# A change to a kernel

A Trainium2 kernel in raw Bass. Each change is traced through the code before it is run; then its result is given, and at the end why.

## The inputs

From the reference program:

~~~python
kernel_name = 'mk_macaron_d1_jaxref_r8_10a83b'
~~~

The reference program's inputs, by name, type and shape:

~~~text
L0_attn_x: float32 [16, 512, 128]
L0_attn_Wq: float32 [128, 128]
L0_attn_bq: float32 [128]
L0_attn_Wk: float32 [128, 128]
L0_attn_bk: float32 [128]
L0_attn_Wv: float32 [128, 128]
L0_attn_bv: float32 [128]
L0_attn_Wo: float32 [128, 128]
L0_attn_bo: float32 [128]
L0_attn_rel_emb: float32 [511, 8]
L0_ffn_ln_gamma: float32 [128]
L0_ffn_ln_beta: float32 [128]
L0_ffn_router_w: float32 [8, 128]
L0_ffn_gate_up_w: float32 [8, 768, 128]
L0_ffn_down_w: float32 [8, 128, 384]
L0_ffn_shared_gate_up_w: float32 [256, 128]
L0_ffn_shared_down_w: float32 [128, 128]
~~~

## The kernel

This version passes the check below. Parts that the changes do not touch are left out, as marked.

~~~python
from contextlib import ExitStack
import numpy as np
import concourse.bass as bass
from concourse import mybir
F32 = mybir.dt.float32
F32R = mybir.dt.float32r
BF16 = mybir.dt.bfloat16
I32 = mybir.dt.int32
U32 = mybir.dt.uint32
ALU = mybir.AluOpType
ACT = mybir.ActivationFunctionType
AX = mybir.AxisListType.X
P = 128
D = 128
B, L = 16, 512
TOK = B * L
NT = TOK // P
JT = L // P
NB = NT // JT
E, FF, SFF = 8, 384, 128
TOPK = 2
FC = FF // P
TR = 2 * P
REG = TOK + TR
ET = (TOPK * TOK) // TR + E - 1
DX = D + 1
NPAD = (TR // P) * E
SPARE = NPAD + (TR // P) * (ET - (TOPK * TOK) // TR)
EARLY = 4
NA = EARLY * TOPK * 8 * P // TR - E
JP = 2 * JT
H, HD = 16, 8
MAXLEN = 256
LN_EPS = 1e-5
A8 = 8
NQ = L // A8
GT = 16
NG = NQ // GT
RELW = L + NQ - 1
KEYS32 = L // 32
REC = 3 * L
RING = 3
NPAIR = 3
BANKS = 2 * NPAIR
NS = 4
AHEAD = 2
VAT = (5, 9, 13, 17)
XT = 14
NORM = (VAT[-1] - GT) // 2 + 2
class Sems:
    def __init__(self, nc, ctx, prefix):
        self.nc, self.ctx, self.prefix, self.made = nc, ctx, prefix, {}
    def __call__(self, name):
        if name not in self.made:
            self.made[name] = self.ctx.enter_context(self.nc.semaphore(f"{self.prefix}_{name}"))
        return self.made[name]
def wait(eng, *pairs):
    pairs = [(s, v) for s, v in pairs if not (isinstance(v, int) and v <= 0)]
    for _, v in pairs:
        if not isinstance(v, int):
            eng.compute_val(v)
    for s, v in pairs:
        eng.wait_ge(s, v)
class Step:
    def __init__(self, lap, r, u=4):
        self.i, self.r, self.u = lap, r, u
    def n(self, off=0):
        return self.i * self.u + (self.r + off)
    def slot(self, off=0, ring=4):
        return (self.r + off) % ring
    def lap(self, off=0, ring=4):
        return self.i * (self.u // ring) + (self.r + off) // ring
    def pairs(self, off):
        return self.i * 2 + ((self.r + off) // 2 + 1)
    def pair(self, off):
        return (self.r + off) // 2 % 2
    def on(self, off, count):
        return not isinstance(self.i, int) or 0 <= self.n(off) < count
def run_steps(eng, first, last, loop_from, loop_to, emit, u=4):
    for s in range(first, loop_from):
        emit(Step(s // u, s % u, u))
    with eng.Fori(loop_from // u, loop_to // u) as i:
        for r in range(u):
            emit(Step(i, r, u))
    for s in range(loop_to, last):
        emit(Step(s // u, s % u, u))
class Chain:
    def __init__(self, eng, sem, base=0):
        self.eng, self.sem, self.base, self.k = eng, sem, base, 0
    def __call__(self, ins):
        ins.then_inc(self.sem, 1)
        self.k += 1
    def hold(self, k=None):
        wait(self.eng, (self.sem, self.base + (self.k if k is None else k)))
def flat(ap):
    return ap.rearrange("p a b -> p (a b)")
def build(nc, T):
    with ExitStack() as top:
        def sb(ctx, name, shape, dt=F32):
            return ctx.enter_context(nc.sbuf_tensor(name, shape, dt))
        def ps(ctx, name, shape):
            return ctx.enter_context(nc.psum_tensor(name, shape, F32))
        def dram(name, shape):
            return nc.dram_tensor(name, shape, F32).ap()
        XR = sb(top, "residual", [P, NT, D])
# ... lines 106 to 114 left out
        K = dict(nc=nc, T=T, sb=sb, ps=ps, XR=XR, ident=ident, mhalf=mhalf, eps=eps, gam=gam, bet=bet, xd=xd, yd=yd,
                 rec=rec, otd=otd)
        for name, shape, dt in (("rT", [P, E], F32), ("w8", [P, E], F32), ("erow", [P, E], F32), ("sgT", [P, SFF], F32),
# ... lines 118 to 121 left out
                                ("wv", [P, D], F32), ("bq", [P, 1], F32), ("bk", [P, 1], F32), ("bv", [P, 1], F32),
                                ("relw", [P, RELW], F32), ("mask", [P, A8], F32), ("maskp", [P, A8], F32),
                                ("sel", [P, P], F32)):
            K[name] = sb(top, "c_" + name, shape, dt)
        K["batch0"] = sb(top, "c_batch0", [P, 7 * L])
        K["KT0"] = K["batch0"][:, 0:2 * L].rearrange("p (c n) -> p c n", c=2)
        K["QA0"], K["QB0"] = (K["batch0"][:, k * L:(k + 2) * L].rearrange("p (c a t) -> p c a t", c=2, a=A8) for k in (2, 4))
        K["VT0"] = K["batch0"][:, 6 * L:]
        K["Os"] = [sb(top, f"c_Os{q}", [P, L]) for q in range(4)]
        K["s_os"] = [top.enter_context(nc.semaphore(f"attn_in{q}")) for q in range(4)]
        K["s_in0"] = top.enter_context(nc.semaphore("qkv_in0"))
# ... lines 133 to 135 left out
def ffn(K, tag, last):
    nc, sb = K["nc"], K["sb"]
    with ExitStack() as c:
        R = dict(
            DD=sb(c, tag + "_pdiff", [P, NT]),
# ... lines 141 to 150 left out
def route(K, tag, R, add_attention):
    nc, T, sb, ps, XR, ident, gam, bet, mhalf, eps, xd, yd = (
        K[k] for k in ("nc", "T", "sb", "ps", "XR", "ident", "gam", "bet", "mhalf", "eps", "xd", "yd"))
# ... lines 154 to 158 left out
    NS = TR // P
    XR8, YR, FAR = 8, 16, 4
    WCH = E * 2 * FF // NB
    NR = 8
    with ExitStack() as c:
# ... lines 164 to 168 left out
        mv = sb(c, tag + "_mv", [P, NT, 2])
        rs = sb(c, tag + "_rs", [P, NT])
        vf = sb(c, tag + "_vf", [P, JP])
        half = sb(c, tag + "_half", [P, JP], I32)
# ... lines 173 to 180 left out
        M = [sb(c, f"{tag}_M{q}", [P, JP, E], BF16) for q in range(2)]
# ... lines 182 to 191 left out
        to = [sb(c, f"{xtag}_to{q}", [P, NS], U32) for q in range(YR)]
# ... lines 193 to 209 left out
        S = Sems(nc, c, tag)
# ... lines 211 to 217 left out
        if add_attention:
            s_os = K["s_os"]
            s_o, s_oa = S("oproj"), S("oadded")
        else:
            s_xa = [S(f"x_in{q}") for q in range(3)]
            s_late, s_w0 = S("late"), S("w_first")
        SX = Sems(nc, c, xtag)
# ... lines 225 to 228 left out
        KA, KC, KD, KE, KR = 8, JT, 18, 8, 12
        NW0, NW, NLATE = 4, 10, 11 + 2 * A8
        SC = 16 * TOPK * JT
        PAIRS = NB // 2
        pads = T["pads"].bitcast(F32)
        def tokens(k):
            return slice(JT * k, JT * k + JT)
        def pad(eng, e):
            row = eng.value_load(row0[0:1, e:e + 1], min_val=0, max_val=E * REG - TR)
            eng.dma_start(xd[bass.ds(row, TR), :], pads[TR * e:TR * e + TR, :]).then_inc(s_x, 16)
        def expert(eng, s, off):
            return eng.value_load(tab[0:1, 0, bass.ds(s.n(off), 1)], min_val=0, max_val=E - 1)
        block = c.enter_context(nc.Block())
        @block.sync
        def _(sp):
            def load_weights(k):
                wait(sp, (s_lo, k - 1))
                sp.dma_start(Wf[k % 2][:], T["WguT"][:, WCH * k:WCH * k + WCH]).then_inc(s_wf[k % 2], 16)
            def load_attention(k):
                wait(sp, (s_o, k - 3))
                sp.dma_start(Os[k % 4][:], K["otd"][k:k + 1, :, :].rearrange("a p n -> (a p) n")).then_inc(s_os[k % 4], 16)
            def load_late():
                for k, t in (("wo", "WoT"), ("bob", "bo"), ("wq", "WqT"), ("wk", "WkT"), ("wv", "WvT"), ("bq", "bq"),
                             ("bk", "bk"), ("bv", "bv"), ("mask", "maska"), ("maskp", "maskp"), ("sel", "sumsel")):
                    sp.dma_start(K[k][:], T[t]).then_inc(s_late, 16)
                for a in range(A8):
                    off = L - 1 - (NQ - 1) - NQ * a
                    for p0 in (a * HD, 64 + a * HD):
                        sp.dma_start(K["relw"][p0:p0 + HD, :], T["relT"][:, off:off + RELW]).then_inc(s_late, 16)
            def load_rows(s):
                q = s.slot()
                row = sp.value_load(tab[0:1, 1, bass.ds(s.n(), 1)], min_val=0, max_val=(E * REG + (SPARE - NPAD) * P) // TR - 1)
                wait(sp, (s_tx, s.n(1 - XR8)), (s_to, s.n(1 - XR8)), (s_ld[q], 16 * s.lap()))
                sp.dma_start(Xs[s.slot(0, XR8)], xd[bass.ds(row * TR, TR), :].rearrange("(g p) d -> p g d", p=P)
                             ).then_inc(s_ld[q], 16)
            if first:
                xv = T["x"].rearrange("(n p) d -> p n d", p=P)
                sp.dma_start(XR[:, 0:8, :], xv[:, 0:8, :]).then_inc(s_xa[0], 16)
                for k in range(2):
                    load_weights(k)
                sp.dma_start(XR[:, 8:24, :], xv[:, 8:24, :]).then_inc(s_xa[1], 16)
                sp.wait_ge(s_w, 16 * NW)
                sp.dma_start(XR[:, 24:64, :], xv[:, 24:64, :]).then_inc(s_xa[2], 16)
            else:
                for k in range(2):
                    load_weights(k)
            sp.dma_start(Wd[:], T["WdT"]).then_inc(s_wd, 16)
            for k in range(2, NB):
                load_weights(k)
                if first and k == NB // 2:
                    load_late()
                if add_attention and k + 2 < NB:
                    load_attention(k + 2)
            sp.wait_ge(s_tab, 2)
            for q in range(4):
                sp.wait_ge(s_sc[q], SC * (2 * EARLY // 4))
            for n in range(XR8):
                load_rows(Step(0, n, XR8))
            sp.dma_start(xd[E * REG:, :], pads[NPAD * P:, :]).then_inc(s_x, 16)
            sp.wait_ge(s_row, 1)
            for e in range(E):
                pad(sp, e)
            sp.wait_ge(s_wd, 16)
            if first:
                sp.wait_ge(s_late, 16 * NLATE)
            run_steps(sp, XR8, NA, XR8, NA, load_rows, XR8)
            sp.wait_ge(s_tab, 4)
            sp.wait_ge(s_x, 16 * (E + 1))
            for q in range(4):
                sp.wait_ge(s_sc[q], SC * (NB // 4))
            run_steps(sp, NA, ET, NA, ET // XR8 * XR8, load_rows, XR8)
        @block.gpsimd
        def _(pool):
            if first:
                pool.wait_ge(s_w, 16 * NW)
            for p in range(PAIRS):
                steps = (2 * p, 2 * p + 1)
                for s in steps:
                    wait(pool, (s_sc[s % 4], SC * (s // 4)))
                    for k in range(TOPK):
                        nc.gpsimd.tensor_copy(n0[k][s % NR][:, :, D].bitcast(U32), tid[:, k, tokens(s)]).then_inc(s_id, 1)
                wait(pool, (s_E, KE * (p + 1)))
                for s in steps:
                    wait(pool, (s_nb, s + 1), (s_id, TOPK * (s + 1)))
                    for j in range(JT):
                        for k in range(TOPK):
                            t = JT * s + j
                            pool.indirect_dma_start(xd, bass.IndirectOffsetOnAxis(idx[:, k, t:t + 1], 0),
                                                    n0[k][s % NR][:, j, :], None).then_inc(s_sc[s % 4], 16)
            for q in range(4):
                pool.wait_ge(s_sc[q], SC * (NB // 4))
            for n in range(ET):
                q, y = n % 4, n % YR
                wait(pool, (s_to, n + 1), (s_y, n + 1), (s_st[q], 16 * NS * (n // 4)))
                for g in range(NS):
                    pool.indirect_dma_start(yd, bass.IndirectOffsetOnAxis(to[y][:, g:g + 1], 0), Ys[y][:, g, :],
                                            None).then_inc(s_st[q], 16)
            for q in range(4):
                pool.wait_ge(s_st[q], 16 * NS * ((ET - q + 3) // 4))
        @block.vector
        def _(dve):
# ... lines 330 to 334 left out
            def bc(col):
                return col.unsqueeze(2).broadcast_to([P, JP, E])
            def residual(s):
                return XR[:, tokens(s), :]
            def add_attn(s):
                wait(dve, (s_o, s + 1))
                tt(residual(s), residual(s), psE[:], ALU.add).then_inc(s_oa, 1)
            def stats(s):
                if add_attention:
                    wait(dve, (s_oa, s + 1))
                elif s in (0, 2, 6):
                    dve.wait_ge(s_xa[(0, 2, 6).index(s)], 16)
                wait(dve, (s_A, KA * (s - 1)))
                for j in range(JT):
                    nc.vector.bn_stats(st[s % 2][:, j, :], XR[:, JT * s + j, :]).then_inc(s_A, 1)
            def aggr(s, j):
                wait(dve, (s_A, KA * s + JT))
                nc.vector.bn_aggr(mv[:, JT * s + j, :], st[s % 2][:, j, :]).then_inc(s_A, 1)
            def refine(p, i):
                ch = Chain(dve, s_rs, KR * p + i)
# ... lines 355 to 371 left out
            def normalize(s):
                wait(dve, (s_rs, KR * (s // 2 + 1)), (s_sc[s % 4], SC * ((s - NR) // 4 + 1)))
                for j in range(JT):
                    t = JT * s + j
                    ts(n0[0][s % NR][:, j, 0:D], XR[:, t, :], mv[:, t, 0:1], rs[:, t:t + 1], ALU.subtract, ALU.mult
                       ).then_inc(s_C, 1)
            def hidden(s):
                wait(dve, (s_sg, s + 1), (s_dn, s - 1))
                tt(h[s % 2][:], psU[:], sg[s % 2][:], ALU.mult).then_inc(s_h, 1)
            def shared(s):
                wait(dve, (s_dn, s + 1))
                stt(out=residual(s), in0=psY[:], scalar=0.5, in1=residual(s), op0=ALU.mult, op1=ALU.add
                    ).then_inc(s_add, 1)
            def low(s):
                w = slice(WCH * s, WCH * s + WCH)
                wait(dve, (s_hi, s + 1))
                tt(Wl[:, w], Wf[s % 2][:], Wh[:, w].bitcast(F32), ALU.subtract).then_inc(s_lo, 1)
# ... lines 389 to 406 left out
                def between():
                    if 0 < p and p + 1 < PAIRS and at[0] < KR:
                        refine(p + 1, at[0])
                        at[0] += 1
# ... lines 411 to 447 left out
            def counted(base):
                cv(tt(cnt[:], run[:], erow[:], ALU.subtract))
                cv.hold()
                cv(ts(ti[:, 0, :], cnt[:], float(base), None, ALU.add))
                cv.hold()
                cv(ts(ti[:, 1, :], ti[:, 0, :], TR.bit_length() - 1, None, ALU.logical_shift_right))
                cv.hold()
                cv(copy(tf[:], ti[:, 1, :]))
            def upto(of):
                cv.hold()
                cv(tt(m[:], lower[:], of[:].unsqueeze(1).broadcast_to([P, E, E]), ALU.mult))
                cv.hold()
                cv(reduce_sum(incl[:], m[:], AX))
            def reached(n):
                cv.hold()
                cv(tt(cm[:, 0:n, :], tau[:, 0:n].unsqueeze(2).broadcast_to([1, n, E]),
                      incl[0:1, :].unsqueeze(1).broadcast_to([1, n, E]), ALU.is_ge))
                cv.hold()
                cv(reduce_sum(tv[:, 0, 0:n], cm[:, 0:n, :], AX))
            def weighted(n, by):
                cv.hold()
                cv(tt(cm[:, 0:n, :], cm[:, 0:n, :], by[0:1, :].unsqueeze(1).broadcast_to([1, n, E]), ALU.mult))
                cv.hold()
                cv(reduce_sum(tv[:, 1, 0:n], cm[:, 0:n, :], AX))
# ... lines 472 to 526 left out
            def split(s, off):
                q, t = s.slot(off, 2), s.slot(off, YR)
                e = expert(dve, s, off)
                wait(dve, (s_xf, s.n(off + 1)), (x_gu, s.n(off - 1)))
                copy(Xh[q][:], Xf[q]).then_inc(s_hl, 1)
                copy(Th[q][:], Wh[:, bass.ds(e * (2 * FF), 2 * FF)].bitcast(F32)).then_inc(s_hl, 1)
                wait(dve, (s_hl, 3 * s.n(off) + 1))
                tt(Xl[q][:], Xf[q], Xh[q][:].bitcast(F32), ALU.subtract).then_inc(s_hl, 1)
                wait(dve, (s_ld[s.slot(off)], 16 * (s.lap(off) + 1)), (s_st[s.slot(off)], 16 * NS * s.lap(off - 12)))
                copy(to[t][:], Xs[s.slot(off, XR8)][:, :, D].bitcast(U32)).then_inc(s_to, 1)
            def tile(s):
# ... lines 538 to 544 left out
                if s.on(0, ET):
                    q = s.slot(0, 2)
                    wait(dve, (x_sg, 2 * s.n() + 1), (x_dn, s.n(-1)))
                    if isinstance(s.i, int) and s.n() == 0:
                        wait(dve, (s_h, NB), (s_dn, NB))
                    tt(xh[q][:, 0:2, :], psGU[q][2], xsg[q][:, 0:2, :], ALU.mult).then_inc(x_h, 1)
                    wait(dve, (x_sg, 2 * s.n(1)))
                    tt(xh[q][:, 2, :], psGU[q][1][:, 1, :], xsg[q][:, 2, :], ALU.mult).then_inc(x_h, 1)
            if first:
                cv(nc.vector.memset(zero[:], 0.0))
# ... lines 555 to 573 left out
            def next_stats(s, k):
                if add_attention:
                    add_attn(s)
                stats(s)
                low(k)
                for j in range(JT):
                    aggr(s, j)
            def best(p, ch):
                lg = psL[:, 0:JP * E].rearrange("p (j e) -> p j e", e=E)
                wait(dve, (s_lg, 2 * p + 2))
                ch(reduce_max(v[:, 0, :], lg, AX))
                if p > 0:
                    shared(2 * p - 1)
                ch.hold()
                ch(tt(z[:], lg, bc(v[:, 0, :]), ALU.subtract))
# ... lines 589 to 640 left out
        def _(act):
# ... lines 642 to 648 left out
            def transposed(s):
                wait(act, (s_tp, s + 1), (s_gu, s - 1))
                nc.scalar.activation(nT[s % 2][:], psT[s % 2][:], ACT.Identity, bias=bet[:], scale=gam[:]).then_inc(s_nT, 1)
            def high(s):
                act.wait_ge(s_wf[s % 2], 16 * (s // 2 + 1))
                nc.scalar.activation(Wh[:, WCH * s:WCH * s + WCH], Wf[s % 2][:], ACT.Copy).then_inc(s_hi, 1)
            def copy_rows(s):
                act.wait_ge(s_C, KC * (s + 1))
                nc.scalar.activation(n0[1][s % NR][:, :, 0:D], n0[0][s % NR][:, :, 0:D], ACT.Copy).then_inc(s_nb, 1)
            def gate(s):
                wait(act, (s_gu, s + 1), (s_h, s - 1))
                nc.scalar.activation(sg[s % 2][:], psG[:], ACT.Silu).then_inc(s_sg, 1)
# ... lines 661 to 676 left out
            def xf(s, off):
                wait(act, (s_tx, s.n(off + 1)), (s_hl, 3 * s.n(off - 1)))
                nc.scalar.activation(Xf[s.slot(off, 2)], bank[0][:, 0:TR], ACT.Identity, bias=bet[:], scale=gam[:]
                                     ).then_inc(s_xf, 1)
            def weights(s, off):
                e = expert(act, s, off)
                nc.scalar.activation(Tl[s.slot(off, 2)][:], Wl[:, bass.ds(e * (2 * FF), 2 * FF)].bitcast(F32),
                                     ACT.Copy).then_inc(s_wl, 1)
            xf(Step(0, 0, XR8), 0)
            act.wait_ge(s_tab, 2)
# ... lines 687 to 691 left out
            def emit(s):
                if s.on(1, ET):
                    xf(s, 1)
                if s.on(0, ET):
                    q = s.slot(0, 2)
                    wait(act, (x_gu, s.n(1)), (x_h, 2 * s.n(-1)))
                    nc.scalar.activation(xsg[q][:, 0:2, :], psGU[q][0], ACT.Silu).then_inc(x_sg, 1)
                    nc.scalar.activation(xsg[q][:, 2, :], psGU[q][1][:, 0, :], ACT.Silu).then_inc(x_sg, 1)
                if s.on(2, ET):
                    weights(s, 2)
# ... lines 702 to 708 left out
        def _(pe):
            def keep_busy(count):
                for _ in range(count):
                    nc.tensor.matmul(psL[:, P:L], zero[:, 0:P], zero[:], start=True, stop=True, skip_group_check=True)
# ... lines 713 to 716 left out
            def transposes(s):
                wait(pe, (s_C, KC * (s + 1)), (s_nT, s - 1))
                for j in range(JT):
                    t = nc.tensor.transpose(psT[s % 2][:, j * P:(j + 1) * P], n0[0][s % NR][:, j, 0:D], ident[:])
                t.then_inc(s_tp, 1)
            def logits(s):
                wait(pe, (s_nT, s + 1), (s_D, KD * (s // 2 - 1) + 2 if s >= 2 else 0))
                for j in range(JT):
                    at = (s % 2 * JT + j) * E
                    t = nc.tensor.matmul(psL[:, at:at + E], nT[s % 2][:, j * P:(j + 1) * P], rT[:],
                                         start=True, stop=True)
                t.then_inc(s_lg, 1)
            def gate_up(s):
                wait(pe, (s_sg, s), (s_h, s))
                nc.tensor.matmul(psG[:], sgT[:], nT[s % 2][:], start=True, stop=True)
                nc.tensor.matmul(psU[:], suT[:], nT[s % 2][:], start=True, stop=True).then_inc(s_gu, 1)
            def down(s):
                wait(pe, (s_h, s + 1), (s_add, s))
                for j in range(JT):
                    t = nc.tensor.matmul(psY[:, j, :], h[s % 2][:, j * P:(j + 1) * P], sdT[:], start=True, stop=True)
                t.then_inc(s_dn, 1)
            def ranks(p):
                mk = M[p % 2]
                if p == 0 and first:
                    pe.wait_ge(s_v, 3)
                wait(pe, (s_D, KD * (p + 1)), (s_E, KE * p))
                nc.tensor.matmul(psR[:, 0:JP * E], trib[:], flat(mk[:]), start=True, stop=False, skip_group_check=True)
                for j in range(JP):
                    r = nc.tensor.matmul(psR[:, (j + 1) * E:(JP + 1) * E], onesb[:],
                                         mk[:, j:j + 1, :].broadcast_to([P, JP - j, E]), start=False,
                                         stop=j == JP - 1, skip_group_check=True)
                r.then_inc(s_rk, 1)
            def oproj(s):
                wait(pe, (s_os[s % 4], 16 * (s // 4 + 1)), (s_oa, s))
                for j in range(JT):
                    t = nc.tensor.matmul(psE[:, j, :], Os[s % 4][:, j * P:(j + 1) * P], wo[:], start=True, stop=True)
                t.then_inc(s_o, 1)
            def tx(s, off):
                q = s.slot(off)
                wait(pe, (s_ld[q], 16 * (s.lap(off) + 1)), (s_xf, s.n(off)))
                if isinstance(s.i, int) and s.n(off) == 0:
                    pe.wait_ge(s_nT, NB)
                for g in range(NS):
                    m = nc.tensor.transpose(psX[:, g, :], Xs[s.slot(off, XR8)][:, g, 0:D], ident[:])
                m.then_inc(s_tx, 1)
            def wait_busy(p):
                wait(pe, (s_D, KD * p + 2))
                keep_busy(8)
                wait(pe, (s_ex, p + 1))
                keep_busy(8)
                wait(pe, (s_D, KD * p + 10))
                keep_busy(8)
# ... lines 769 to 771 left out
            for p in range(PAIRS):
# ... lines 773 to 791 left out
                down(a)
                if more and a + 4 < NB:
                    oproj(a + 4)
                keep_busy(10)
# ... lines 796 to 799 left out
            def emit(s):
                if s.on(1, ET):
                    tx(s, 1)
                if s.on(0, ET):
                    q = s.slot(0, 2)
                    if isinstance(s.i, int) and s.n() == 1:
                        wait(pe, (s_sg, NB), (s_h, NB))
                        if add_attention:
# ... lines 808 to 817 left out
                if s.on(-1, ET):
                    q = s.slot(-1, 2)
                    e = expert(pe, s, -1)
                    if isinstance(s.i, int) and s.n() == 1:
                        pe.wait_ge(s_add, NB)
                    wait(pe, (x_h, 2 * s.n()), (s_y, s.n(-1)))
                    for k in range(FC):
                        w = Wd[:, bass.ds(e * FC + k, 1), :].rearrange("p o n -> p (o n)")
                        for g in range(NS):
                            m = nc.tensor.matmul(xY[:, g, :], xh[q][:, k, g * P:(g + 1) * P], w,
                                                 start=k == 0 and g == 0, stop=k == FC - 1 and g == NS - 1,
                                                 skip_group_check=True)
                    m.then_inc(x_dn, 1)
# ... lines 831 to 834 left out
def load_batch(sp, K, b, tiles, sem, which):
    KT, QA, QB, VT = tiles
    rec = K["rec"]
    def halves(at):
        return rec[b, :, at:at + L].rearrange("(c p) n -> p c n", c=2)
    qa = QA[:].rearrange("p c a t -> p c (a t)")
    qb = QB[:].rearrange("p c h t -> p (c h) t")
    for k in which:
# ... lines 843 to 846 left out
        elif k == 3:
            sp.dma_start(qa[64:128, :, 0:L - 1], halves(0)[:, :, 1:L]).then_inc(sem, 16)
        elif k < 4 + 2 * A8:
            a = (k - 4) // 2
            p0 = a * HD
# ... lines 852 to 858 left out
def combine(K, tag, R, last):
    nc, T, sb, ps, XR, ident, mhalf, eps, yd, rec = (
        K[k] for k in ("nc", "T", "sb", "ps", "XR", "ident", "mhalf", "eps", "yd", "rec"))
    G1, G2 = R["G1"], R["G2"]
    tag = tag + "c"
    with ExitStack() as c:
        Y = [sb(c, f"{tag}_Y{q}", [P, TOPK, JT, D]) for q in range(4)]
        S = Sems(nc, c, tag)
# ... lines 867 to 869 left out
        KC, KA = 2 * JT, 2 * JT
        if not last:
# ... lines 872 to 877 left out
            ve = sb(c, tag + "_ve", [P, JT])
            rs = [sb(c, f"{tag}_rs{q}", [P, JT]) for q in range(4)]
            xn = [sb(c, f"{tag}_xn{q}", [P, JT, D]) for q in range(2)]
            xT = sb(c, tag + "_xT", [P, L])
# ... lines 882 to 888 left out
        def _(sp):
            yv = yd[0:TOPK * TOK, :].rearrange("(k n p) d -> p k n d", k=TOPK, p=P)
            def load(s, off):
                q = s.slot(off)
                wait(sp, (s_cb, KC * s.n(off - 3)))
                for k in range(TOPK):
                    sp.dma_start(Y[q][:, k, :, :], yv[:, k, bass.ds(JT * s.n(off), JT), :]).then_inc(s_ga[q], 16)
            for k in range(2):
                load(Step(0, k), 0)
            def emit(s):
                if s.on(2, NB):
                    load(s, 2)
                if last and s.on(-1, NB):
                    wait(sp, (s_cb, KC * s.n()))
                    ov = T["out"].rearrange("(n p) d -> p n d", p=P)[:, bass.ds(JT * s.n(-1), JT), :]
                    sp.dma_start(ov, XR[:, bass.ds(JT * s.n(-1), JT), :]).then_inc(s_st[s.slot(-1)], 16)
                if not last and s.on(-3, NB):
                    q, b = s.slot(-3), s.n(-3)
                    wait(sp, (s_f, 3 * s.n(-2)), (s_r, s.n(-2)))
                    sp.dma_start(rec[bass.ds(b, 1), :, :].rearrange("a p n -> (a p) n"), rc[q][:]
                                 ).then_inc(s_st[q], 16)
            run_steps(sp, 0, NB - 4, 4, NB - 4, emit)
            for n in range(NB - 4, NB + 3):
                emit(Step(n // 4, n % 4))
                if not last and n < NB:
                    if n == NB - 4:
                        sp.wait_ge(s_st[0], 16)
                    load_batch(sp, K, 0, (K["KT0"], K["QA0"], K["QB0"], K["VT0"]), K["s_in0"], range(n % 4, 21, 4))
            for q in range(4):
                sp.wait_ge(s_st[q], 16 * (NB // 4))
        @block.gpsimd
        def _(pool):
            if last:
                return
            def emit(s):
                if s.on(-1, NB):
                    q = s.slot(-1)
                    wait(pool, (s_A, KA * s.n()))
                    nc.gpsimd.tensor_tensor(ve[:], mv[q][:, :, 1], eps[:], ALU.add).then_inc(s_rs, 1)
                    wait(pool, (s_rs, 2 * s.n(-1) + 1), (s_C, JT * s.n(-3)))
                    nc.gpsimd.tensor_tensor(rs[q][:], ve[:], mhalf[:], ALU.pow).then_inc(s_rs, 1)
            run_steps(pool, 0, NB + 1, 4, NB, emit)
        @block.vector
        def _(dve):
            def emit(s):
                if s.on(-1, NB):
                    q = s.slot(-1)
                    wait(dve, (s_ga[q], 16 * TOPK * (s.lap(-1) + 1)))
                    for k, gate in ((0, G1), (1, G2)):
                        for j in range(JT):
                            t = JT * s.n(-1) + j
                            x = XR[:, bass.ds(t, 1), :].rearrange("p o d -> p (o d)")
                            nc.vector.scalar_tensor_tensor(out=x, in0=Y[q][:, k, j, :], scalar=gate[:, bass.ds(t, 1)],
                                                           in1=x, op0=ALU.mult, op1=ALU.add).then_inc(s_cb, 1)
                        wait(dve, (s_cb, KC * s.n(-1) + JT * (k + 1)))
                if last:
                    return
                if s.on(-1, NB):
                    wait(dve, (s_A, KA * s.n(-1)))
                if s.on(-2, NB):
                    q = s.slot(-2)
                    wait(dve, (s_rs, 2 * s.n(-1)), (s_tp, s.n(-3)))
                    for j in range(JT):
                        nc.vector.tensor_scalar(xn[s.slot(-2, 2)][:, j, :],
                                                flat(XR[:, bass.ds(JT * s.n(-2) + j, 1), :]),
                                                mv[q][:, j, 0:1], rs[q][:, j:j + 1], ALU.subtract, ALU.mult
                                                ).then_inc(s_C, 1)
                if s.on(-1, NB):
                    for j in range(JT):
                        nc.vector.bn_stats(st[:, j, :], flat(XR[:, bass.ds(JT * s.n(-1) + j, 1), :])).then_inc(s_A, 1)
                    wait(dve, (s_A, KA * s.n(-1) + JT))
                if s.on(-3, NB):
                    q, q2 = s.slot(-3), s.slot(-3, 2)
                    wait(dve, (s_f, 3 * s.n(-2)), (s_st[q], 16 * s.lap(-3)))
                    nc.vector.transpose(rc[q][:, 2 * L:3 * L], Vf[q2][:]).then_inc(s_r, 1)
                if s.on(-1, NB):
                    for j in range(JT):
                        nc.vector.bn_aggr(mv[s.slot(-1)][:, j, :], st[:, j, :]).then_inc(s_A, 1)
            run_steps(dve, 0, NB + 3, 8, NB, emit)
        if last:
            return
        @block.scalar
        def _(act):
            nc.scalar.activation(bks[:], bk[:], ACT.Copy, scale=isq).then_inc(s_bk, 1)
            act.wait_ge(s_bk, 1)
            def emit(s):
                if s.on(-2, NB):
                    q2 = s.slot(-2, 2)
                    wait(act, (s_tp, s.n(-1)), (s_mm, 3 * s.n(-2)))
                    nc.scalar.activation(xT[:], psT[:], ACT.Copy).then_inc(s_xT, 1)
                    q = s.slot(-2)
                    wait(act, (s_r, s.n(-3)), (s_st[q], 16 * s.lap(-2)))
                    r = rc[q]
                    for n, (dst, bias, scale) in enumerate(((r[:, 0:L], bq, 1.0), (r[:, L:2 * L], bks, isq),
                                                            (Vf[q2][:], bv, 1.0))):
                        wait(act, (s_mm, 3 * s.n(-2) + n + 1))
                        nc.scalar.activation(dst, psQ[n][:], ACT.Identity, bias=bias[:], scale=scale
                                             ).then_inc(s_f, 1)
            run_steps(act, 0, NB + 2, 4, NB, emit)
        @block.tensor
        def _(pe):
            def emit(s):
                if s.on(-2, NB):
                    wait(pe, (s_C, JT * s.n(-1)), (s_xT, s.n(-2)))
                    for j in range(JT):
                        m = nc.tensor.transpose(psT[:, j * P:(j + 1) * P], xn[s.slot(-2, 2)][:, j, :], ident[:])
                    m.then_inc(s_tp, 1)
                    wait(pe, (s_xT, s.n(-1)), (s_f, 3 * s.n(-2)))
                    for n, w in enumerate((wq, wk, wv)):
                        nc.tensor.matmul(psQ[n][:], w[:], xT[:], start=True, stop=True).then_inc(s_mm, 1)
            run_steps(pe, 0, NB + 2, 4, NB, emit)
def attention(K):
    nc, T, sb, ps, rec, otd = (K[k] for k in ("nc", "T", "sb", "ps", "rec", "otd"))
    with ExitStack() as c:
        R, mask, maskp, sel, bob, XR = (K[k] for k in ("relw", "mask", "maskp", "sel", "bob", "XR"))
        KT = [K["KT0"]] + [sb(c, f"keys{s}", [P, 2, L]) for s in range(1, RING)]
        QA = [K["QA0"]] + [sb(c, f"queries_by_head{s}", [P, 2, A8, NQ]) for s in range(1, RING)]
        QB = [K["QB0"]] + [sb(c, f"queries_by_row{s}", [P, 2, A8, NQ]) for s in range(1, RING)]
        VT = [K["VT0"]] + [sb(c, f"values{s}", [P, L]) for s in range(1, RING)]
        SK = [sb(c, f"stat_keys{s}", [P, 2, A8, A8]) for s in range(NS)]
        SR = [sb(c, f"stat_rel{s}", [P, 2, A8, A8]) for s in range(NS)]
        nmx = [sb(c, f"neg_max{s}", [P, 2]) for s in range(NPAIR)]
        Pr = [sb(c, f"probs{s}", [P, 2, L]) for s in range(NPAIR)]
        PT = [sb(c, f"probs_T{s}", [P, KEYS32, GT, 4, A8]) for s in range(2)]
        W = [sb(c, f"values_diag{s}", [P, 4, KEYS32, 4, HD]) for s in range(2)]
        rs = sb(c, "row_sum", [P, 2, GT])
        rr = sb(c, "row_recip", [P, 2, GT])
        X = [sb(c, f"recip_spread{s}", [P, GT, A8]) for s in range(2)]
        ri = sb(c, "recip_out", [P, GT, A8])
        OT = [sb(c, f"attn_out{s}", [P, A8, NQ]) for s in range(RING)]
        psS = [ps(c, f"ps_scores{s}", [P, 2, L]) for s in range(NPAIR)]
        psV = [ps(c, f"ps_values{s}", [P, 2, GT, A8]) for s in range(2)]
        S = Sems(nc, c, "att")
        (s_ex, s_qk, s_sc, s_mx, s_p, s_tr, s_wz, s_we, s_pv, s_rr, s_x, s_ri, s_o) = (
            S(x) for x in ("expanded", "qk", "scores", "max", "probs", "transposed", "wzero",
                           "wexp", "pv", "recip", "spread", "recip_out", "out"))
        s_ot = S("out_st")
        s_in = [K["s_in0"]] + [S(f"qkv_in{s}") for s in range(1, RING)]
        NIN = 16 * (2 * A8 + 5)
        block = c.enter_context(nc.Block())
        @block.sync
        def _(sp):
            def load(b):
                q = b % RING
                load_batch(sp, K, b, (KT[q], QA[q], QB[q], VT[q]), s_in[q], range(2 * A8 + 5))
            for b in range(1, RING):
                load(b)
            for b in range(1, B + 1):
                q = (b - 1) % RING
                sp.wait_ge(s_o, b * NG)
                sp.dma_start(otd[b - 1], OT[q][:].rearrange("p a t -> p (a t)")).then_inc(s_ot, 16)
                sp.wait_ge(s_ot, 16 * b)
                if b == B - 4:
                    for k in range(4):
                        sp.dma_start(K["Os"][k][:], otd[k]).then_inc(K["s_os"][k], 16)
                if b + 2 < B:
                    sp.wait_ge(s_sc, b * NQ)
                    sp.wait_ge(s_ex, b * NQ)
                    sp.wait_ge(s_we, 4 * b)
                    load(b + 2)
        @block.gpsimd
        def _(pool):
            mk = mask[:].unsqueeze(2).broadcast_to([P, A8, A8]).unsqueeze(1).broadcast_to([P, 2, A8, A8])
            mr = mask[:].unsqueeze(1).broadcast_to([P, A8, A8]).unsqueeze(1).broadcast_to([P, 2, A8, A8])
            mq = maskp[:].unsqueeze(1).broadcast_to([P, GT, A8])
            def spread(G):
                pool.wait_ge(s_rr, G + 1)
                wait(pool, (s_pv, G - 1))
                nc.gpsimd.tensor_tensor(X[G % 2][:], rr[:, G % 2, :].unsqueeze(2).broadcast_to([P, GT, A8]), mq, ALU.mult
                                        ).then_inc(s_x, 1)
            for b in range(B):
                q = b % RING
                pool.wait_ge(s_in[q], NIN * (b // RING + 1))
                for t in range(0, NQ, 2):
                    u = (b * NQ + t) // 2
                    if u >= NS:
                        pool.wait_ge(s_sc, 2 * (u - NS) + 2)
                    qk = QA[q][:, :, :, t].unsqueeze(2).broadcast_to([P, 2, A8, A8])
                    nc.gpsimd.tensor_tensor(SK[u % NS][:], qk, mk, ALU.mult).then_inc(s_ex, 1)
                    qr = QB[q][:, :, :, t].unsqueeze(3).broadcast_to([P, 2, A8, A8])
                    nc.gpsimd.tensor_tensor(SR[u % NS][:], qr, mr, ALU.mult).then_inc(s_ex, 1)
                    G = (b * NQ + t) // GT - 1
                    if t % GT == XT and G >= 0:
                        spread(G)
                    if t == NQ // 2:
                        x = XR[:, JT * b:JT * b + JT, :]
                        nc.gpsimd.tensor_tensor(x, x, bob[:].unsqueeze(1).broadcast_to([P, JT, D]), ALU.add)
            spread(B * NG - 1)
        @block.tensor
        def _(pe):
            def values(G, part):
                if part == 0:
                    pe.wait_ge(s_tr, (G + 1) * (GT // 2))
                    wait(pe, (s_o, G - 1))
                    pe.wait_ge(s_we, 4 * (G // NG + 1))
                each = KEYS32 // len(VAT)
                w = W[G // NG % 2]
                for r in range(part * each, (part + 1) * each):
                    for hh in range(4):
                        nc.tensor.matmul(psV[G % 2][32 * hh:32 * hh + 32, 0, :, :].rearrange("p t a -> p (t a)"),
                                         w[:, hh, r, :, :].rearrange("p k d -> p (k d)"), PT[G % 2][:, r, :, hh, :],
                                         start=(r == 0), stop=(r == KEYS32 - 1))
                if part == len(VAT) - 1:
                    pe.wait_ge(s_x, G + 1)
                    for hh in range(4):
                        m = nc.tensor.matmul(psV[G % 2][32 * hh:32 * hh + 32, 1, :, :].rearrange("p t a -> p (t a)"),
                                             sel[:, 32 * hh:32 * hh + 32],
                                             X[G % 2][:].rearrange("p t a -> p (t a)"), start=True, stop=True)
                    m.then_inc(s_pv, 1)
            def keys_part(n, h):
                b, q = n // NQ, n // NQ % RING
                if h == 0:
                    if n % NQ == 0:
                        pe.wait_ge(s_in[q], NIN * (b // RING + 1))
                    if n % 2 == 0:
                        pe.wait_ge(s_ex, n + 2)
                    wait(pe, (s_p, n - BANKS + 1))
                out = psS[n // 2 % NPAIR][64 * h:64 * h + 64, n % 2, :]
                p = slice(64 * (n % 2), 64 * (n % 2) + 64)
# ... lines 1108 to 1111 left out
            def rel_part(n, h):
                w0 = NQ - 1 - n % NQ
                if h == 0:
                    pe.wait_ge(s_qk, n + 1)
                out = psS[n // 2 % NPAIR][64 * h:64 * h + 64, n % 2, :]
                p = slice(64 - 64 * (n % 2), 128 - 64 * (n % 2))
                m = nc.tensor.matmul(out, SR[n // 2 % NS][p, h, :, :].rearrange("p h a -> p (h a)"),
                                     R[p, w0:w0 + L], start=False, stop=True)
                if h == 1:
                    m.then_inc(s_sc, 1)
# ... lines 1122 to 1124 left out
            for n in range(B * NQ):
# ... lines 1126 to 1129 left out
                        keys_part(n + AHEAD, h)
                    if n % 2 == 0:
                        rel_part(n, h)
                for part, at in enumerate(VAT):
                    if (n - at) % GT == 0 and (n - at) // GT >= 1:
                        values((n - at) // GT - 1, part)
            for G in range(B * NG - 2, B * NG):
                for part, at in enumerate(VAT):
                    if (G + 1) * GT + at >= B * NQ:
                        values(G, part)
        @block.vector
        def _(dve):
            for w in W:
                nc.vector.memset(w[:], 0.0).then_inc(s_wz, 1)
            def transpose(U):
                G, pair = U // (GT // 2), U % (GT // 2)
                dve.wait_ge(s_p, 2 * U + 2)
                if pair == 0:
                    wait(dve, (s_pv, G - 1))
                nc.vector.transpose(PT[G % 2][:, :, 2 * pair:2 * pair + 2, :, :].rearrange("p r i h a -> p r (i h a)"),
                                    Pr[U % NPAIR][:].rearrange("p i (r x) -> p r i x", x=32)).then_inc(s_tr, 1)
            def recip(G):
                dve.wait_ge(s_p, GT * (G + 1))
                nc.vector.reciprocal(rr[:, G % 2, :], rs[:, G % 2, :]).then_inc(s_rr, 1)
            def norm(G):
                b, g = G // NG, G % NG
                dve.wait_ge(s_ri, G + 1)
                nc.vector.tensor_tensor(OT[b % RING][:, :, g * GT:(g + 1) * GT].rearrange("p a t -> p t a"), psV[G % 2][:, 0, :, :],
                                        ri[:], ALU.mult).then_inc(s_o, 1)
            for U in range(B * NQ // 2):
                G, pair = U // (GT // 2) - 1, U % (GT // 2)
                dve.wait_ge(s_sc, 2 * U + 2)
                wait(dve, (s_p, 2 * U + 2 - BANKS))
                nc.vector.reduce_max(nmx[U % NPAIR][:], psS[U % NPAIR][:], AX, negate=True).then_inc(s_mx, 1)
                if U >= 1:
                    transpose(U - 1)
                if pair == 0 and G >= 0:
                    recip(G)
                if pair == NORM and G >= 1:
                    norm(G - 1)
            transpose(B * NQ // 2 - 1)
            recip(B * NG - 1)
            norm(B * NG - 2)
            norm(B * NG - 1)
        @block.scalar
        def _(act):
            def spread_out(G):
                wait(act, (s_o, G))
                act.wait_ge(s_pv, G + 1)
                nc.scalar.activation(ri[:], psV[G % 2][:, 1, :, :], ACT.Copy).then_inc(s_ri, 1)
            for n in range(B * NQ):
                b, U, G, tt = n // NQ, n // 2, n // GT, n % GT
                s = U % NPAIR
                if n % 2 == 0:
                    act.wait_ge(s_mx, U + 1)
                    wait(act, (s_tr, U + 1 - NPAIR))
                if tt == 0:
                    wait(act, (s_rr, G - 1))
                nc.scalar.activation(Pr[s][:, n % 2, :], psS[s][:, n % 2, :], ACT.Exp, bias=nmx[s][:, n % 2:n % 2 + 1],
                                     accum_out=rs[:, G % 2, tt:tt + 1]).then_inc(s_p, 1)
                if tt == 2 * NORM - 2 and G >= 2:
                    spread_out(G - 2)
                k = n % NQ
                if 0 <= k < 4:
                    q = b % RING
                    act.wait_ge(s_wz, 2)
                    wait(act, (s_pv, (b - 1) * NG))
                    act.wait_ge(s_in[q], NIN * (b // RING + 1))
                    p = slice(32 * k, 32 * k + 32)
                    src = VT[q][p, :].rearrange("p (r hh d) -> p hh r d", hh=4, d=HD)
                    nc.scalar.activation(W[b % 2][p, :, :, k, :], src, ACT.Copy).then_inc(s_we, 1)
            spread_out(B * NG - 2)
            spread_out(B * NG - 1)
_F = np.float32
def kernel(**inputs):
    import concourse.bacc as _bacc
    from concourse.bass_utils import run_bass_kernel_spmd as _run
    a = {k[3:]: np.asarray(v) for k, v in inputs.items()}
    gu, dn = a["ffn_gate_up_w"], a["ffn_down_w"]
    sgu, sdn = a["ffn_shared_gate_up_w"], a["ffn_shared_down_w"]
    rel = a["attn_rel_emb"]
    rel = np.concatenate([rel[MAXLEN - 1:], rel, np.repeat(rel[-1:], L - 1 - (MAXLEN - 1), axis=0)])
    arrays = {
        "x": a["attn_x"].reshape(TOK, D),
        "ident": np.eye(P, dtype=_F),
        "w8": np.broadcast_to(np.arange(E, 0, -1, dtype=_F), (P, E)),
        "maska": np.concatenate([np.kron(np.eye(A8, dtype=_F), np.ones((HD, 1), _F))] * 2),
        "maskp": np.tile(np.eye(A8, dtype=_F), (H, 1)),
        "sumsel": np.einsum("kK,hH,ad->khaHKd", np.eye(4, dtype=_F), np.eye(4, dtype=_F), np.ones((A8, HD), _F)).reshape(P, P),
        "gamma": a["ffn_ln_gamma"].reshape(D, 1),
        "beta": a["ffn_ln_beta"].reshape(D, 1),
# ... lines 1221 to 1240 left out
    T = {k[3:]: nc.dram_tensor(k, v.shape, U32 if v.dtype == np.uint32 else F32, kind="ExternalInput").ap()
         for k, v in arrays.items()}
    T["out"] = nc.dram_tensor("out", (TOK, D), F32, kind="ExternalOutput").ap()
# ... lines 1244 to 1247 left out
~~~

## The check

Each version is built for the chip and then run in the instruction-level simulator with its race detector on. The run must end, and the outputs must be finite and agree with the reference within bounds. A version can fail by a data race, a semaphore race, a deadlock, NaN or inf, wrong values, a read of memory that it has not written, or a refusal by the build. The simulator fills memory that was never written with NaN and refuses most reads of bytes that still belong to an earlier tile.

## Change 1, to the kernel above

~~~diff
--- before.py
+++ after.py
@@ -46,6 +46,7 @@
 AHEAD = 2
 VAT = (5, 9, 13, 17)
 XT = 14
+XN = 12
 NORM = (VAT[-1] - GT) // 2 + 2
 class Sems:
     def __init__(self, nc, ctx, prefix):
@@ -1013,15 +1014,16 @@
         W = [sb(c, f"values_diag{s}", [P, 4, KEYS32, 4, HD]) for s in range(2)]
         rs = sb(c, "row_sum", [P, 2, GT])
         rr = sb(c, "row_recip", [P, 2, GT])
+        minus = sb(c, "minus_one", [P, GT])
         X = [sb(c, f"recip_spread{s}", [P, GT, A8]) for s in range(2)]
-        ri = sb(c, "recip_out", [P, GT, A8])
+        ri = sb(c, "out_recip", [P, 2, GT, A8])
         OT = [sb(c, f"attn_out{s}", [P, A8, NQ]) for s in range(RING)]
         psS = [ps(c, f"ps_scores{s}", [P, 2, L]) for s in range(NPAIR)]
         psV = [ps(c, f"ps_values{s}", [P, 2, GT, A8]) for s in range(2)]
         S = Sems(nc, c, "att")
         (s_ex, s_qk, s_sc, s_mx, s_p, s_tr, s_wz, s_we, s_pv, s_rr, s_x, s_ri, s_o) = (
             S(x) for x in ("expanded", "qk", "scores", "max", "probs", "transposed", "wzero",
-                           "wexp", "pv", "recip", "spread", "recip_out", "out"))
+                           "wexp", "pv", "recip", "spread", "out_copied", "out"))
         s_ot = S("out_st")
         s_in = [K["s_in0"]] + [S(f"qkv_in{s}") for s in range(1, RING)]
         NIN = 16 * (2 * A8 + 5)
@@ -1051,11 +1053,22 @@
             mk = mask[:].unsqueeze(2).broadcast_to([P, A8, A8]).unsqueeze(1).broadcast_to([P, 2, A8, A8])
             mr = mask[:].unsqueeze(1).broadcast_to([P, A8, A8]).unsqueeze(1).broadcast_to([P, 2, A8, A8])
             mq = maskp[:].unsqueeze(1).broadcast_to([P, GT, A8])
+            nc.gpsimd.memset(minus[:], -1.0).then_inc(s_wz, 1)
+            pool.wait_ge(s_wz, 1)
             def spread(G):
+                pool.wait_ge(s_p, GT * (G + 1))
+                wait(pool, (s_pv, G - 1))
+                nc.gpsimd.tensor_tensor(rr[:, G % 2, :], rs[:, G % 2, :], minus[:], ALU.pow).then_inc(s_rr, 1)
                 pool.wait_ge(s_rr, G + 1)
-                wait(pool, (s_pv, G - 1))
                 nc.gpsimd.tensor_tensor(X[G % 2][:], rr[:, G % 2, :].unsqueeze(2).broadcast_to([P, GT, A8]), mq, ALU.mult
                                         ).then_inc(s_x, 1)
+            def norm(G):
+                b, g = G // NG, G % NG
+                pool.wait_ge(s_ri, G + 1)
+                if b >= RING:
+                    pool.wait_ge(s_ot, 16 * (b - RING + 1))
+                nc.gpsimd.tensor_tensor(OT[b % RING][:, :, g * GT:(g + 1) * GT].rearrange("p a t -> p t a"), ri[:, 0, :, :],
+                                        ri[:, 1, :, :], ALU.mult).then_inc(s_o, 1)
             for b in range(B):
                 q = b % RING
                 pool.wait_ge(s_in[q], NIN * (b // RING + 1))
@@ -1070,16 +1083,20 @@
                     G = (b * NQ + t) // GT - 1
                     if t % GT == XT and G >= 0:
                         spread(G)
+                    if t % GT == XN and G >= 1:
+                        norm(G - 1)
                     if t == NQ // 2:
                         x = XR[:, JT * b:JT * b + JT, :]
                         nc.gpsimd.tensor_tensor(x, x, bob[:].unsqueeze(1).broadcast_to([P, JT, D]), ALU.add)
             spread(B * NG - 1)
+            norm(B * NG - 2)
+            norm(B * NG - 1)
         @block.tensor
         def _(pe):
             def values(G, part):
                 if part == 0:
                     pe.wait_ge(s_tr, (G + 1) * (GT // 2))
-                    wait(pe, (s_o, G - 1))
+                    wait(pe, (s_ri, G - 1))
                     pe.wait_ge(s_we, 4 * (G // NG + 1))
                 each = KEYS32 // len(VAT)
                 w = W[G // NG % 2]
@@ -1148,35 +1165,19 @@
                     wait(dve, (s_pv, G - 1))
                 nc.vector.transpose(PT[G % 2][:, :, 2 * pair:2 * pair + 2, :, :].rearrange("p r i h a -> p r (i h a)"),
                                     Pr[U % NPAIR][:].rearrange("p i (r x) -> p r i x", x=32)).then_inc(s_tr, 1)
-            def recip(G):
-                dve.wait_ge(s_p, GT * (G + 1))
-                nc.vector.reciprocal(rr[:, G % 2, :], rs[:, G % 2, :]).then_inc(s_rr, 1)
-            def norm(G):
-                b, g = G // NG, G % NG
-                dve.wait_ge(s_ri, G + 1)
-                nc.vector.tensor_tensor(OT[b % RING][:, :, g * GT:(g + 1) * GT].rearrange("p a t -> p t a"), psV[G % 2][:, 0, :, :],
-                                        ri[:], ALU.mult).then_inc(s_o, 1)
             for U in range(B * NQ // 2):
-                G, pair = U // (GT // 2) - 1, U % (GT // 2)
                 dve.wait_ge(s_sc, 2 * U + 2)
                 wait(dve, (s_p, 2 * U + 2 - BANKS))
                 nc.vector.reduce_max(nmx[U % NPAIR][:], psS[U % NPAIR][:], AX, negate=True).then_inc(s_mx, 1)
                 if U >= 1:
                     transpose(U - 1)
-                if pair == 0 and G >= 0:
-                    recip(G)
-                if pair == NORM and G >= 1:
-                    norm(G - 1)
             transpose(B * NQ // 2 - 1)
-            recip(B * NG - 1)
-            norm(B * NG - 2)
-            norm(B * NG - 1)
         @block.scalar
         def _(act):
             def spread_out(G):
                 wait(act, (s_o, G))
                 act.wait_ge(s_pv, G + 1)
-                nc.scalar.activation(ri[:], psV[G % 2][:, 1, :, :], ACT.Copy).then_inc(s_ri, 1)
+                nc.scalar.activation(ri[:], psV[G % 2][:], ACT.Copy).then_inc(s_ri, 1)
             for n in range(B * NQ):
                 b, U, G, tt = n // NQ, n // 2, n // GT, n % GT
                 s = U % NPAIR
@@ -1192,7 +1193,7 @@
                 k = n % NQ
                 if 0 <= k < 4:
                     q = b % RING
-                    act.wait_ge(s_wz, 2)
+                    act.wait_ge(s_wz, 3)
                     wait(act, (s_pv, (b - 1) * NG))
                     act.wait_ge(s_in[q], NIN * (b // RING + 1))
                     p = slice(32 * k, 32 * k + 32)
~~~

### Trace

1. The hunks in order.
 - New constant `XN = 12`.
 - New SBUF tile `minus` [P, GT]. `ri` grows from [P, GT, A8] to [P, 2, GT, A8]. The `s_ri` string is renamed.
 - Pool: a memset of `minus` increments `s_wz`, and Pool waits `s_wz` >= 1. `spread` gains a wait on `s_p` and a `pow` into `rr` that increments `s_rr`. A new `norm` reads `ri`, writes `OT`, increments `s_o` and waits on `s_ot`.
 - Pool loop: `norm(G - 1)` at t % 16 == 12, and two `norm` calls at the end.
 - PE: `values` part 0 waits on `s_ri` instead of `s_o`.
 - Vector: `recip` and `norm` are removed with their `s_p` and `s_ri` waits.
 - Scalar: `spread_out` copies all of `psV[G % 2]`. The `s_wz` threshold goes from 2 to 3.

2. Space. `ri` grows from 512 to 1024 bytes per partition and `minus` takes 64 bytes. That is 576 bytes of growth. The printed attention tiles plus the residual and `batch0` come to roughly 190 to 195 KiB, against about 208 KiB usable by the Trainium skill's SBUF page. The growth is small.

3. Operand legality. Pool's `pow` reads `rs` and `minus`, both SBUF, and writes `rr` in SBUF. Pool's `norm` reads `ri[:, 0]` and `ri[:, 1]`, both SBUF, where the old Vector form read `psV`. Pool therefore never touches PSUM. The Scalar copy reads [P, 2, 16, 8], 256 fp32 or 1 KiB, and its output has the same shape. Values: rs^-1 equals the reciprocal, and slot 0 (values) times slot 1 (spread reciprocal) is the old product.

4. `psV` reuse. Is the values half safe when `values(G, 0)` overwrites psV[G % 2]? Its previous user is G-2, and the only reader is now `spread_out(G - 2)`. PE waits `s_ri` >= G-1, which is the completion of copy G-2. For G = 2 that is `s_ri` >= 1, meaning copy 0. The reader is covered.

5. `ri` reuse. `spread_out(G)` waits `s_o` >= G, so `norm(G-1)` has read `ri`. `norm(G)` waits `s_ri` >= G+1. Both directions are held.

6. `rr` and `rs`. `pow` for G waits `s_p` >= 16(G+1), so all 16 accumulator outputs have landed. Scalar's first Exp of tile G waits `s_rr` >= G-1, the read of `rs` for G-2. `rr[G % 2]` was last read by the multiply of G-2. `s_pv` >= G-1 means PE finished G-2 after its own wait `s_x` >= G-1. The multiply then waits `s_rr` >= G+1 after the `pow`, as the Trainium skill's GPSIMD page asks when cores differ.

7. `OT` reuse. RING is 3. For b = 3, `norm` waits `s_ot` >= 16, so the store of batch 0 has landed. For b = 15 it waits 16*13, covering batch 12. SP issues each store only after waiting for the previous one, so these counts are not mixed. The store of b-1 waits `s_o` >= 4b, with all increments from Pool `norm` calls, each ordered through `s_ri` and Scalar's `s_o` wait. This closes.

8. Deadlock on the first trips. Pool `spread(0)` is at t = 30 and needs `s_p` >= 16. Expansions through token 31 are issued by then, and PE's scores through 15 need only `s_ex` up to about 18. `norm(0)` is at t = 44 and needs `s_ri` >= 1. Scalar gives this at n = 34 (2*NORM-2 = 2, G = 2), after `s_pv` >= 1. PE gives that at n = 33, having looked ahead to token 35 with `s_ex` >= 36. Pool has already issued expansions through token 45. No cycle.

9. Middle and last trips. For tile 30, Pool at position 12 calls `norm(28)` and needs `s_ri` >= 29. Scalar supplies it at tile 30 position 2, after waiting `s_o` >= 28, which is `norm(27)` at Pool tile 29. The `s_rr` >= 29 wait at Scalar tile 30 is met by `spread(28)` at tile 29, position 14. At the end Pool does `spread(63)` with `s_p` >= 1024 and `s_pv` >= 62, then `norm(62)` with `s_ri` >= 63. Scalar's `spread_out(62)` needs `s_o` >= 62, met by `norm(61)` in the loop. `spread_out(63)` then needs `s_o` >= 63, met by `norm(62)`. The tail terminates.

10. `s_wz`. Who increments it now? Vector does: `for w in W: nc.vector.memset(w[:], 0.0).then_inc(s_wz, 1)`, twice. Pool does: `nc.gpsimd.memset(minus[:], -1.0).then_inc(s_wz, 1)`, once. All three begin at the start of the block on independent engines, with no wait between them. Pool then runs `pool.wait_ge(s_wz, 1)`. That threshold is below the total of 3. The value 1 can come from Vector's first memset or from Pool's own. The wait is meant to establish that `minus` is written, yet either increment lets it through. No printed line orders Vector's first increment after the wait, or Pool's before Vector's.

11. Does the ambiguity become a data fault? The first reader of `minus` is the `pow` in `spread(0)`, behind `s_p` >= 16. Scalar after Exp n = 0 executes `act.wait_ge(s_wz, 3)`, which needs all three increments, and only then issues Exp n = 1. Thus `s_p` >= 16 implies the Pool memset completed. The bytes of `minus` are safe and the numbers would come out right. The semaphore wait in step 10 remains ambiguous, because the later chain does not order the increments against that earlier wait.

12. Scalar's threshold of 3 equals the full total, so every increment is needed and order does not matter. The removed Vector waits held nothing else: `transpose` keeps `s_p` and `s_pv`, and `reduce_max` keeps `s_sc` and `s_p`.

13. Weighing. Buffers, counts and the tail close. The one finding is Pool's `s_wz` >= 1, reachable by unordered increments of Vector or Pool. It is present on every schedule, comes at the very start of the attention block, and has correct data behind it. With a detector that examines waits against their possible increments, the forecast is a semaphore race there, ahead of any data symptom.

Verdict before the run: it fails with a semaphore race (chance of passing: 13 in 100).

### Result

The version failed with a semaphore race.

~~~text
SemaphoreRace: Pool (I-9511) waits for semaphore $184 att_wzero >= 1, which can be met by Pool (I-9509) (incremented it to 1) and also by DVE (I-22849) (incremented it to 2), DVE (I-22850) (incremented it to 3): on hardware the wait may pass after either.
~~~

## Trying a fix

Step 10 found it: the message's Pool I-9509 is the `minus` memset, DVE I-22849 and I-22850 the two `W` memsets, and waiting Pool I-9511 is `pool.wait_ge(s_wz, 1)`. The repair must give Pool's increment its own semaphore and return Scalar's `s_wz` threshold to Vector's two.

~~~diff
--- before.py
+++ after.py
@@ -1025,5 +1025,5 @@
             S(x) for x in ("expanded", "qk", "scores", "max", "probs", "transposed", "wzero",
                            "wexp", "pv", "recip", "spread", "out_copied", "out"))
-        s_ot = S("out_st")
+        s_ot, s_mo = S("out_st"), S("minus_one")
         s_in = [K["s_in0"]] + [S(f"qkv_in{s}") for s in range(1, RING)]
         NIN = 16 * (2 * A8 + 5)
@@ -1054,6 +1054,6 @@
             mr = mask[:].unsqueeze(1).broadcast_to([P, A8, A8]).unsqueeze(1).broadcast_to([P, 2, A8, A8])
             mq = maskp[:].unsqueeze(1).broadcast_to([P, GT, A8])
-            nc.gpsimd.memset(minus[:], -1.0).then_inc(s_wz, 1)
-            pool.wait_ge(s_wz, 1)
+            nc.gpsimd.memset(minus[:], -1.0).then_inc(s_mo, 1)
+            pool.wait_ge(s_mo, 1)
             def spread(G):
                 pool.wait_ge(s_p, GT * (G + 1))
@@ -1194,5 +1194,5 @@
                 if 0 <= k < 4:
                     q = b % RING
-                    act.wait_ge(s_wz, 3)
+                    act.wait_ge(s_wz, 2)
                     wait(act, (s_pv, (b - 1) * NG))
                     act.wait_ge(s_in[q], NIN * (b // RING + 1))
~~~

`s_mo` has one increment, so its wait names exactly the `minus` memset. `s_wz` again has only Vector's two, both counted by Scalar's threshold of 2; leaving 3 would deadlock. One more semaphore is needed; the message's number, 184, leaves room below 256. The main risk is a fault in the moved `norm` or the `pow` that the race hid, but the waits on `s_ri`, `s_o`, `s_rr` and `s_ot` recount cleanly. Chance of passing: 88 in 100.

The patched version passed the check.

The run confirms the patch and no hunk by itself; no chip ran it. It cures the wait, adds no cross-engine order and keeps all of the change but its last hunk, Scalar's threshold of 3, for one more semaphore. Two phrases overstate. In the cause, "must give Pool's increment its own semaphore", and in the forecast, "One more semaphore is needed": by the code, `pool.wait_ge(s_wz, 3)` counts every increment too, holding Pool for both Vector memsets. That form was not run.

## Why change 1 failed

By the rule that the message applies, an increment that a wait for at least a count leaves uncounted, and that could meet the wait in place of a counted one, is safe only when ordered after the wait or after the increments that it counts. Before the change, Scalar's wait for 2 counted both increments of `s_wz`.

Only the checker objects, by the code: as step 11 found, `minus` is written before its first reader even if Pool's own wait passes early. A chip run of the failing version: not run.

The trace in hindsight. The forecast of the failure was right, and step 10 decided it. Step 11 correctly found that the bytes of `minus` are still protected by Scalar's wait for 3.

Step 2 is false in "come to roughly 190 to 195 KiB": the printed attention tiles, `XR` and `batch0` sum to 182,616 bytes after the change, about 178.3 KiB before any padding. The growth of 576 bytes is right.

The patched version keeps the new `spread`, `norm` and `psV` waits and passes, which agrees with steps 4 to 9 in the simulator.

To carry over. When a change adds an increment to a semaphore, list for each wait on it the increments that the wait leaves uncounted: each that could meet the wait in place of a counted one must be ordered after the wait or after the increments that it counts, even where later waits protect the data.
